# A change to a kernel

A Trainium2 kernel in Tile for eight cores. Each change is traced through the code before it is run; then its result is given, and at the end why.

## The inputs

From the reference program:

~~~python
kernel_name = 'mk_adaln_d1_jaxref_r8_ee359a'
~~~

The reference program's inputs, by name, type and shape, before any split over the cores:

~~~text
L0_attn_x: bfloat16 [4, 256, 512]
L0_attn_Wq: bfloat16 [512, 512]
L0_attn_Wk: bfloat16 [512, 128]
L0_attn_Wv: bfloat16 [512, 128]
L0_attn_Wo: bfloat16 [512, 512]
L0_ffn_w12: bfloat16 [1024, 512]
L0_ffn_b12: bfloat16 [1024]
L0_ffn_w3: bfloat16 [512, 512]
L0_ffn_b3: bfloat16 [512]
L0_c: bfloat16 [4, 512]
L0_wmod: bfloat16 [512, 3072]
~~~

## The kernel

This version passes the check below.

~~~python
import numpy as np
import ml_dtypes
import concourse.bass as bass
from concourse import mybir
from concourse.libnrt import (
    TRN2_NUM_CORES_PER_NODE,
    PhysicalAddress,
    get_dma_mask_from_physical,
    logical_to_physical_core_id,
)
A = mybir.ActivationFunctionType
O = mybir.AluOpType
BF = mybir.dt.bfloat16
F32 = mybir.dt.float32
CORES = ("core_a", "core_b", "hbm")
GROUPS = [list(range(8))]
def input_shard_spec():
    return {
        "L0_attn_x": (("core_a", "core_b"), None, None),
        "L0_ffn_w12": (CORES, None),
        "L0_ffn_w3": (CORES, None),
        "L0_wmod": (None, CORES),
    }
def _consts():
    inv = 1.0 / 10000.0 ** (np.arange(0, 16, 2) / 16.0)
    rot = np.zeros((128, 128), np.float32)
    for j in range(4):
        b = 32 * j
        for r in range(8):
            for a, c in ((r, r), (r + 24, r), (r + 8, r + 8), (r + 16, r + 8),
                         (r + 8, r + 16), (r + 16, r + 16), (r, r + 24), (r + 24, r + 24)):
                rot[b + a, b + c] = 1.0
    perm = np.zeros((2, 128, 256), np.float32)
    rest = np.zeros((2, 128, 256 + 128 + 128), np.float32)
    for h in range(2):
        order = [np.arange(64) + 64 * blk for blk in (h, 1 - h, 3 - h, 2 + h)]
        t0 = np.concatenate(order[:2])
        t1 = np.concatenate(order[2:])
        tok = np.concatenate([t0, t1])
        ang = tok[None, :] * inv[:, None]
        cos, sin = np.cos(ang), np.sin(ang)
        rest[h, :, 0:256] = np.tile(np.concatenate([cos, cos, sin, -sin], 0), (4, 1))
        for k, t in enumerate((t0, t1)):
            perm[h, t - 128 * k, 128 * k + np.arange(128)] = 1.0
            rest[h, :, 256 + 64 * k:320 + 64 * k] = t[:, None] <= t[None, :64]
        rest[h, :, 384:512] = rot
    return perm.astype(ml_dtypes.bfloat16), rest.astype(ml_dtypes.bfloat16)
def kernel(tc, ins, outs):
    E = mybir.EngineType
    with (
        tc.sbuf_pool(name="sb", bufs=1) as sb,
        tc.psum_pool(name="ps", bufs=1) as ps,
        tc.manual_schedule(engines={E.PE, E.Activation, E.DVE, E.Pool, E.SP}),
    ):
        _body(tc, ins, outs, sb, ps)
def _body(tc, ins, outs, sb, ps):
    nc = tc.nc
    E = mybir.EngineType
    pe, dve, act, pool, sp = nc.tensor, nc.vector, nc.scalar, nc.gpsimd, nc.sync
    ins = {k: v[tuple(slice(None) for _ in v.shape)] for k, v in ins.items()}
    x, out = ins["L0_attn_x"], outs[0][:, :, :]
    cperm, crest = _consts()
    cperm = nc.inline_tensor(cperm, name="adaln_perm")
    crest = nc.inline_tensor(crest, name="adaln_rest")
    def T(name, shape, dt=BF, **kw):
        return sb.tile(shape, dt, name=name, **kw)
    def S(name, dt=F32):
        return ps.tile([128, 2, 512 if dt is F32 else 1024], dt, tag="S", bufs=2, name=name)
    def OB(name, shape, dt=F32):
        return ps.tile(list(shape), dt, tag="o", bufs=2, name=name)
    def TB(name, shape, dt=F32):
        return ps.tile(list(shape), dt, tag="t", bufs=2, name=name)
    ones = T("ones", [128, 512])
    onef = T("onef", [128, 1], F32)
    eps = T("eps", [128, 1], F32)
    vz = T("vz", [128, 2, 8, 48])
    oz = T("oz", [128, 48])
    every = T("every", [128, 7, 512])
    ident = T("ident", [128, 128])
    sel = T("sel", [8, 8, 128])
    c16 = T("c16", [16, 128])
    wm = T("wm", [128, 4, 384])
    x01 = T("x01", [128, 2, 512])
    xt = [x01[:, k, :] for k in range(2)]
    pmt = T("pmt", [128, 256])
    cst = T("cst", [128, 512])
    wk = T("wk", [128, 4, 128])
    wv = T("wv", [128, 4, 128])
    wq = [T(f"wq{s}", [128, 4, 256]) for s in range(2)]
    wo = T("wo", [128, 4, 512])
    w12s = T("w12s", [128, 512])
    w3s = T("w3s", [64, 512])
    b12 = T("b12", [1, 1024])
    b3 = T("b3", [1, 512])
    kp = "(c p) f -> p c f"
    wmd = ins["L0_wmod"].rearrange(kp, p=128)
    wqd = ins["L0_attn_Wq"].rearrange(kp, p=128)
    sp.dma_start(out=x01[:], in_=x[0].rearrange("(k p) f -> p k f", p=128))
    sp.dma_start(out=c16[:], in_=ins["L0_c"].rearrange("b (c p) -> (b c) p", p=128))
    sp.dma_start(out=wm[:, 0:2], in_=wmd[:, 0:2])
    sp.dma_start(out=wm[:, 2:4], in_=wmd[:, 2:4])
    pid = sp.partition_id()
    h01 = pid % 2
    sp.dma_start(out=pmt[:], in_=cperm[bass.ds(h01, 1), :, :].rearrange("o p f -> (o p) f"))
    sp.dma_start(out=wq[0][:], in_=wqd[:, :, 0:256])
    act.preload_act_table(A.Silu)
    rope = cst[:, 0:256]
    mask = [cst[:, 256:320], cst[:, 320:384]]
    rotP = cst[:, 384:512]
    perm = [pmt[:, 0:128], pmt[:, 128:256]]
    dve.memset(ones[:], 1.0)
    pool.affine_select(out=ident[:], in_=ones[:, 0:128], pattern=[[-1, 128]], compare_op=O.is_equal,
                       fill=0.0, base=0, channel_multiplier=1)
    pool.memset(eps[:], 1e-5)
    pool.memset(onef[:], 1.0)
    pool.memset(vz[:], 0.0)
    pool.memset(oz[:], 0.0)
    pool.memset(oz[:, 16:32], 1.0)
    pool.tensor_copy(sel[:], ident[0:8, 0:8].unsqueeze(2).to_broadcast([8, 8, 128]))
    early = S("early")
    def warm(n, cols=512):
        for _ in range(n):
            pe.matmul(early[:, 0, 0:cols], ones[:, 0:128], ones[:, 0:cols], start=True, stop=True)
    warm(4)
    sc16 = T("sc16", [16, 128])
    sct = T("sct", [128, 4, 4])
    act.activation(sc16[:], c16[:], A.Silu)
    act.preload_act_table_set("natural_log_exp_and_others")
    act.dma_start(out=wk[:], in_=ins["L0_attn_Wk"].rearrange(kp, p=128))
    pool.memset(every[:], 0.0)
    warm(1)
    warm(1, 192)
    pct = TB("pct", (128, 16), BF)
    pe.transpose(pct[:], sc16[:], ident[0:16, 0:16])
    mv = [T(f"mv{k}", [128, 2], F32) for k in range(3)]
    rs = [T(f"rs{k}", [128, 1], F32) for k in range(3)]
    hn = [T(f"hn{k}", [128, 512]) for k in range(2)]
    def stats(k, srcs):
        st = T(f"st{k}", [128, len(srcs), 6], F32)
        for i, src in enumerate(srcs):
            dve.bn_stats(st[:, i, :], src)
        dve.bn_aggr(mv[k][:], st[:].rearrange("p n s -> p (n s)"))
    def norm_x(k):
        dve.tensor_scalar(hn[k][:], xt[k][:], mv[k][:, 0:1], rs[k][:, 0:1], op0=O.subtract, op1=O.mult)
    stats(0, [xt[0][:]])
    dve.tensor_copy(sct[:], pct[:].rearrange("p (b c) -> p c b", b=4))
    warm(1)
    warm(1, 128)
    pm = TB("pm", (128, 3, 4))
    def pm_mm(k):
        for j in range(3):
            pe.matmul(pm[:, j, :], wm[:, k, 128 * j:128 * (j + 1)], sct[:, k, :], start=k == 0 and j == 0, stop=k == 3,
                      skip_group_check=True)
    pm_mm(0)
    pm_mm(1)
    pm_mm(2)
    pm_mm(3)
    warm(1)
    warm(1, 256)
    wk2 = T("wk2", [128, 4, 8, 2, 16])
    wk5 = wk[:].rearrange("p c (g d) -> p c g d", g=8)
    msend = T("msend", [128, 8, 3], F32)
    st1 = T("st1", [128, 1, 6], F32)
    dve.bn_stats(st1[:, 0, :], xt[1][:])
    for h in range(2):
        dve.tensor_scalar(msend[:].rearrange("p (b h) j -> p b h j", h=2)[:, :, h, :],
                          pm[:].rearrange("p j b -> p b j"), 1.0, None, op0=O.mult)
    dve.bn_aggr(mv[1][:], st1[:].rearrange("p n s -> p (n s)"))
    act.activation(rs[0][:], mv[0][:, 1:2], A.Ln, bias=eps[:, 0:1])
    act.activation(rs[1][:], mv[1][:, 1:2], A.Ln, bias=eps[:, 0:1])
    act.activation(rs[0][:], rs[0][:], A.Exp, scale=-0.5)
    act.activation(rs[1][:], rs[1][:], A.Exp, scale=-0.5)
    norm_x(0)
    norm_x(1)
    dve.tensor_copy(wk2[:], wk5.unsqueeze(3).to_broadcast([128, 4, 8, 2, 16]))
    act.copy(cst[0:1, 0:1], msend[0:1, 0, 0:1])
    sp.dma_start(out=cst[:], in_=crest[bass.ds(h01, 1), :, :].rearrange("o p f -> (o p) f"))
    sp.dma_start(out=wq[1][:], in_=wqd[:, :, 256:512])
    sp.dma_start(out=wv[:], in_=ins["L0_attn_Wv"].rearrange(kp, p=128))
    sp.dma_start(out=w12s[:], in_=ins["L0_ffn_w12"])
    sp.dma_start(out=w3s[:], in_=ins["L0_ffn_w3"])
    wod = ins["L0_attn_Wo"].rearrange("(s a i d) f -> s i a d f", s=2, a=8, i=2, d=16)
    for s in range(2):
        for i in range(2):
            sp.dma_start(out=wo[:, 2 * s + i, :], in_=wod[s, i])
    sp.dma_start(out=b12[:], in_=ins["L0_ffn_b12"].unsqueeze(0))
    sp.dma_start(out=b3[:], in_=ins["L0_ffn_b3"].unsqueeze(0))
    modr = T("modr", [128, 8, 3], F32)
    with tc.collective(replica_groups=GROUPS, shared_outs=[modr[:]], sems=1) as cc:
        (recv,) = cc.sems
        inc = cc.remote_dma_broadcast_einops(modr[:], msend[:], remote_sem=recv, rearrange="R p S f -> S p R f")
        cc.wait_inc(recv, inc, acquire=[modr[:]])
    mod = modr[:].rearrange("p r j -> p (r j)")
    sa, ca, ga, sb_, cb, gb = (mod[:, 4 * i:4 * i + 4] for i in range(6))
    wq2 = T("wq2", [128, 4, 2, 4, 4, 2, 16])
    wq6 = [w[:].rearrange("p c (j i d) -> p c i j d", j=4, i=4) for w in wq]
    wkd = wk2[:].rearrange("p c (s j) a d -> p c s (j a d)", s=2)
    wqd_ = wq2[:].rearrange("p c s i j a d -> p c s i (j a d)")
    def dupq(eng, c, s):
        eng.tensor_copy(wq2[:, c, s], wq6[s][:, c].unsqueeze(3).to_broadcast([128, 4, 4, 2, 16]))
    phT = [OB("phT", (128, 2, 256), BF) for _ in range(2)]
    phf = [phT[f // 2][:, f % 2, :] for f in range(4)]
    for k in range(2):
        for f in range(4):
            pe.transpose(phf[f][:, 128 * k:128 * (k + 1)], hn[k][:, 128 * f:128 * (f + 1)], perm[k])
        warm(1, 256)
    warm(1, 256)
    ca1 = T("ca1", [128, 4], F32)
    hT = T("hT", [128, 4, 256])
    dve.tensor_scalar(ca1[:], ca, 1.0, None, op0=O.add)
    cb1 = T("cb1", [128, 4], F32)
    sg = T("sg", [128, 2, 4], F32)
    ab = T("ab", [128, 2, 4], F32)
    gc = T("gc", [128, 8])
    gT = T("gT", [8, 128])
    gbc = []
    gab = mod.rearrange("p (k f) -> p k f", f=4)[:, 2:6:3, :]
    def mod_h(eng, f):
        if eng is act:
            act.activation(hT[:, f, :], phf[f], A.Identity, scale=ca1[:, f:f + 1], bias=sa[:, f:f + 1])
        else:
            dve.tensor_scalar(hT[:, f, :], phf[f], ca1[:, f:f + 1], sa[:, f:f + 1], op0=O.mult, op1=O.add)
    def gate_rows(n, where):
        pg = where("pg", (128, 512))
        for f in range(4):
            pe.matmul(pg[:, 128 * f:128 * (f + 1)], sel[:, 4 * n + f, :], gT[:], start=True, stop=True)
        g = T(f"gbc{n}", [128, 512])
        gbc.append(g)
        return lambda eng: (eng.copy if eng is act else eng.tensor_copy)(g[:], pg[:])
    mod_h(dve, 0)
    mod_h(act, 2)
    mod_h(dve, 1)
    mod_h(act, 3)
    dve.tensor_scalar(sg[:], gab, 0.0, 0.5, op0=O.is_ge, op1=O.subtract)
    dupq(pool, 1, 0)
    dupq(dve, 0, 0)
    dve.tensor_tensor(ab[:], gab, sg[:], op=O.mult)
    dupq(dve, 2, 0)
    dve.scalar_tensor_tensor(gc[:].rearrange("p (k f) -> p k f", k=2), ab[:], 0.125, sg[:], op0=O.max, op1=O.mult)
    dupq(pool, 3, 0)
    pool.tensor_scalar(cb1[:], cb, 1.0, None, op0=O.add)
    kcs = T("kcs", [128, 2, 256])
    krT = T("krT", [128, 2, 256])
    qT = [T(f"qT{s}", [128, 4, 128]) for s in range(2)]
    qown = hT[:].rearrange("p c (k t) -> p c k t", k=2)[:, :, :, 0:64]
    rq = rope.rearrange("p (k t) -> p k t", k=2)[:, :, 0:64].unsqueeze(1).to_broadcast([128, 2, 2, 64])
    pk = [None, None]
    pq = [[None, None], [None, None]]
    forder = (0, 2, 1, 3)
    zorder = (0, 1, 2, 3)
    def k_mm(s):
        pk[s] = OB("pk", (128, 256))
        for n, c in enumerate(forder):
            pe.matmul(pk[s][:], wkd[:, c, s], hT[:, c, :], start=n == 0, stop=n == 3)
    def k_rope(s):
        dve.tensor_tensor(kcs[:, s, :], pk[s][:], rope, op=O.mult)
    def k_rot(s):
        pr = OB("pr", (128, 256))
        pe.matmul(pr[:], rotP, kcs[:, s, :], start=True, stop=True)
        if s:
            dve.tensor_copy(krT[:, s, :], pr[:])
        else:
            act.copy(krT[:, s, :], pr[:])
    def q_mm(s, b, ap):
        for i in range(2):
            for n, c in enumerate(forder):
                pe.matmul(ap[:, 128 * i:128 * i + 128].rearrange("p (k t) -> p k t", k=2), wqd_[:, c, s, 2 * b + i],
                          qown[:, c], start=n == 0, stop=n == 3)
        pq[s][b] = ap
    def q_rope(s, b):
        dve.tensor_tensor(qT[s][:, 2 * b:2 * b + 2, :].rearrange("p i (k t) -> p i k t", k=2),
                          pq[s][b].rearrange("p (i k t) -> p i k t", i=2, k=2), rq, op=O.mult)
    k_mm(0)
    k_rope(0)
    pqa = S("pqa")
    q_mm(0, 0, pqa[:, 0, 0:256])
    q_rope(0, 0)
    q_mm(0, 1, early[:, 1, 0:256])
    q_rope(0, 1)
    k_rot(0)
    pgt = TB("pgt", (8, 128), BF)
    pe.transpose(pgt[:], gc[:], ident[:])
    dve.tensor_scalar(gT[:], pgt[:], 4.0, None, op0=O.mult)
    k_mm(1)
    dupq(dve, 2, 1)
    dupq(dve, 3, 1)
    k_rope(1)
    gdram = nc.dram_tensor("gate_row", (512,), BF)[:]
    sp.dma_start(out=gdram.rearrange("(f p) -> f p", f=4), in_=gT[4:8, :])
    gbc1 = (T("gbc1", [128, 512]))
    sp.dma_start(out=gbc1[:], in_=gdram.unsqueeze(0).to_broadcast([128, 512]))
    et = {}
    oT = T("oT", [128, 2, 256])
    lnl = T("lnl", [128, 2, 256], F32)
    def scores0(u):
        s, j0 = divmod(2 * u, 4)
        t0 = S("t0")
        for d in range(2):
            j = j0 + d
            r = slice(32 * j, 32 * j + 32)
            pe.matmul(t0[:, d, :], krT[r, s, 0:128], qT[s][r], start=True, stop=True, tile_position=(32 * j, 0))
        e0 = T("e0", [128, 8, 128], bufs=4)
        act.activation(e0[:].rearrange("p (d i) t -> p d (i t)", d=2), t0[:], A.Exp, scale=0.25)
        et[u] = [e0]
    def scores1(u):
        s, j0 = divmod(2 * u, 4)
        t1 = [TB("t1", (128, 256)) for _ in range(2)]
        for d in range(2):
            j = j0 + d
            r = slice(32 * j, 32 * j + 32)
            pe.matmul(t1[d][:], krT[r, s, 128:256], qT[s][r, :, 64:128], start=True, stop=True,
                      tile_position=(32 * j, 0))
        e1 = T("e1", [128, 8, 64], bufs=4)
        for d in range(2):
            act.activation(e1[:, 4 * d:4 * d + 4, :].rearrange("p i t -> p (i t)"), t1[d][:], A.Exp, scale=0.25)
        et[u].append(e1)
    def mask0(u, eng=dve):
        e0 = et[u][0]
        eng.tensor_tensor(e0[:, :, 0:64], e0[:, :, 0:64], mask[0].unsqueeze(1).to_broadcast([128, 8, 64]), op=O.mult)
    def mask1(u, eng=dve):
        e1 = et[u][1]
        eng.tensor_tensor(e1[:], e1[:], mask[1].unsqueeze(1).to_broadcast([128, 8, 64]), op=O.mult)
    def pvs(s, kts=(0, 1), ws=(0, 1)):
        for kt in kts:
            for w in ws:
                for hh in range(2):
                    z = slice(16 - 16 * hh, 48 - 16 * hh)
                    for j in range(4):
                        ek = et[2 * s + j // 2][kt]
                        o = oL[s][w][32 * j:32 * j + 32, :].rearrange("p (i q) -> p i q", i=2)
                        i0 = 4 * (j % 2) + 2 * hh
                        lhsT = oz[:, z] if w else vz[:, kt, 4 * s + j, z]
                        pe.matmul(o[:, :, 64:128] if kt else o, lhsT, ek[:, i0:i0 + 2, :],
                                  start=kt == 0 and hh == 0 and (s == 1 or w == 0), stop=kt == 1 and hh == 1,
                                  tile_position=(0, 32 * j), skip_group_check=True)
    def log_sum(s):
        act.activation(lnl[:, s, :], oL[s][1], A.Ln)
    def norm(s):
        rl = T("rl", [128, 256], F32, bufs=2)
        for i in range(2):
            c = slice(128 * i, 128 * i + 128)
            act.activation(rl[:, c], lnl[:, s, c], A.Exp, scale=-1.0)
            dve.tensor_tensor(oT[:, s, c], oL[s][0][:, c], rl[:, c], op=O.mult)
    def check_sq(s):
        act.activation(sq[:, s, :], lnl[:, s, :], A.Square)
    def check_exp(s):
        act.activation(sq[:, s, :], sq[:, s, :], A.Exp, scale=0.022, accum_out=okc[:, s:s + 1])
    wog = T("wog", [128, 4, 512])
    w3g = T("w3g", [128, 4, 512])
    bcol = T("bcol", [128, 8], F32)
    b3g = T("b3g", [1, 512])
    for c in range(2):
        dupq(pool, c, 1)
    scores0(0)
    scores1(0)
    pq1 = [OB("pq1", (128, 256)), None]
    q_mm(1, 0, pq1[0][:])
    q_rope(1, 0)
    k_rot(1)
    scores0(1)
    mask0(0, pool)
    pq1[1] = S("pq1")
    q_mm(1, 1, pq1[1][:, 0, 0:256])
    q_rope(1, 1)
    scores1(1)
    mask1(0, pool)
    gate_rows(0, OB)(dve)
    scores0(2)
    pv = OB("pv", (128, 2, 128))
    for k in range(2):
        for c in range(4):
            pe.matmul(pv[:, k, :], hT[:, c, 128 * k:128 * (k + 1)], wv[:, c, :], start=c == 0, stop=c == 3)
    scores1(2)
    scores0(3)
    mask0(1)
    mask1(1)
    dve.tensor_copy(vz[:, :, :, 16:32], pv[:].rearrange("p k (g d) -> p k g d", g=8))
    mask0(2)
    pw = OB("pw", (128, 768), BF)
    for c in range(4):
        pe.transpose(pw[:, 128 * c:128 * (c + 1)], w12s[:, 128 * c:128 * (c + 1)], ident[:])
    for c in range(4):
        pe.transpose(pw[:, 512 + 64 * c:512 + 64 * (c + 1)], w3s[:, 128 * c:128 * (c + 1)], ident[0:64, 0:64])
    for c in range(2):
        pool.tensor_tensor(wog[:, c, :], wo[:, c, :], gbc[0][:], op=O.mult)
    wsend = T("wsend", [128, 768])
    dve.tensor_copy(wsend[:], pw[:])
    wall = T("wall", [128, 8, 768])
    with tc.collective(replica_groups=GROUPS, shared_outs=[wall[:]], sems=1) as cc:
        (recv,) = cc.sems
        inc = cc.remote_dma_broadcast_einops(wall[:], wsend[:], remote_sem=recv, repeat="R p f -> S p R f")
        cc.wait_inc(recv, inc, acquire=[wall[:]])
    w12T = wall[:, :, 0:512].rearrange("p r (c m) -> p r c m", c=4)
    w3T = wall[:, :, 512:768].rearrange("p r (c n) -> p r c n", c=4)
    for c in range(2, 3):
        pool.tensor_tensor(wog[:, c, :], wo[:, c, :], gbc[0][:], op=O.mult)
    def w3_gate(eng, c):
        eng.tensor_tensor(w3g[:, c, :].rearrange("p (r n) -> p r n", r=8), w3T[:, :, c, :],
                          gbc1[:].rearrange("p (r n) -> p r n", r=8), op=O.mult)
    for c in range(3):
        w3_gate(pool, c)
    oLt = [OB("oL", (128, 2, 256)) for _ in range(2)]
    oL = [[oLt[0][:, 0, :], oLt[0][:, 1, :]], [oLt[1][:, 0, :], S("l1")[:, 0, 0:256]]]
    mask1(2)
    scores1(3)
    pvs(0)
    px = [TB("px", (128, 256)) for _ in range(2)]
    def x_mm(px):
        for b in range(2):
            pe.matmul(px[b][0:64, :], perm[0][:, 0:64], xt[0][:, 256 * b:256 * (b + 1)], start=True, stop=False,
                      skip_group_check=True)
            pe.matmul(px[b][64:128, :], perm[1][:, 0:64], xt[1][:, 256 * b:256 * (b + 1)], start=True, stop=False,
                      skip_group_check=True)
    def wo_mm(px, c, stop=False, bs=(0, 1)):
        for b in bs:
            pe.matmul(px[b][:], oT[:, c // 2, 128 * (c % 2):128 * (c % 2) + 128], wog[:, c, 256 * b:256 * (b + 1)],
                      start=False, stop=stop, skip_group_check=True)
    okc = T("okc", [128, 2], F32)
    bad = T("bad", [1, 1], mybir.dt.int32)
    sq = T("sq", [128, 2, 256], F32)
    pc = []
    def check_sum():
        pc.append(OB("pc", (1, 1)))
        for s in range(2):
            pe.matmul(pc[0][:], okc[:, s:s + 1], onef[:], start=s == 0, stop=s == 1)
    def check_flag():
        dve.tensor_scalar(bad[:], pc[0][:], 3.7e32, 0.0, op0=O.is_le, op1=O.is_equal)
        return nc.values_load(bad[0:1, 0:1], engines=[E.PE, E.Activation, E.DVE], min_val=0, max_val=1)
    mask0(3)
    mask1(3)
    dve.tensor_tensor(wog[:, 3, :], wo[:, 3, :], gbc[0][:], op=O.mult)
    dve.tensor_tensor(b3g[:], b3[:], gbc1[0:1, :], op=O.mult)
    pvs(1, (0,))
    log_sum(0)
    pvs(1, (1,), (1,))
    norm(0)
    check_sq(0)
    log_sum(1)
    pvs(1, (1,), (0,))
    x_mm(px)
    wo_mm(px, 0)
    wo_mm(px, 1)
    norm(1)
    check_exp(0)
    check_sq(1)
    check_exp(1)
    for b in range(2):
        wo_mm(px, 2, bs=(b,))
        wo_mm(px, 3, True, bs=(b,))
    def safe_attention():
        pmx = TB("pmx", (128, 128), BF)
        nm = T("nm", [128, 256], F32)
        pe.transpose(pmx[:], cst[:, 256:384], ident[:])
        dve.memset(nm[0:64, 128:256], -1e30)
        dve.memset(nm[64:128, 0:128], 0.0)
        dve.tensor_scalar(nm[0:64, 0:128], pmx[0:64, :], 1.0, 1e30, op0=O.subtract, op1=O.mult)
        dve.tensor_scalar(nm[64:128, 128:256], pmx[64:128, :], 1.0, 1e30, op0=O.subtract, op1=O.mult)
        on = T("on", [128, 2, 2, 4, 2, 16])
        for h in range(32):
            s, j, hh, ii = h // 16, h // 4 % 4, h // 2 % 2, h % 2
            r = slice(32 * j, 32 * j + 32)
            p = S("psafe")
            pe.matmul(p[:, 0, 0:256], qT[s][r, h % 4, :], krT[r, s, :], start=True, stop=True,
                      tile_position=(32 * j, 0))
            sm = T("sm", [128, 256], F32, bufs=2)
            mx = T("mx", [128, 1], F32, bufs=2)
            ls = T("ls", [128, 1], F32, bufs=2)
            es = T("es", [128, 256], bufs=2)
            eT = T("eT", [128, 2, 128], bufs=2)
            dve.tensor_tensor(sm[:], p[:, 0, 0:256], nm[:], op=O.add)
            dve.reduce_max(mx[:], sm[:], axis=mybir.AxisListType.X)
            dve.tensor_scalar(mx[:], mx[:], -0.25, None, op0=O.mult)
            act.activation(es[:], sm[:], A.Exp, scale=0.25, bias=mx[:, 0:1], accum_out=ls[:])
            pT = TB("pT", (128, 2, 128), BF)
            for kt in range(2):
                pe.transpose(pT[:, kt, :], es[:, 128 * kt:128 * kt + 128], ident[:])
            dve.tensor_copy(eT[:], pT[:])
            po = OB("po", (128, 16))
            for kt in range(2):
                pe.matmul(po[:], eT[:, kt, :], vz[:, kt, 4 * s + j, 16:32], start=kt == 0, stop=kt == 1)
            dve.reciprocal(ls[:], ls[:])
            dve.tensor_scalar(on[:, s, ii, j, hh, :], po[:], ls[:, 0:1], None, op0=O.mult)
        for s in range(2):
            for ii in range(2):
                pT = TB("pT", (128, 2, 128), BF)
                pe.transpose(pT[:, 0, :], on[:, s, ii].rearrange("p j h d -> p (j h d)"), ident[:])
                dve.tensor_copy(oT[:, s, 128 * ii:128 * ii + 128], pT[:, 0, :])
    res = T("res", [128, 512])
    def rest(px, guarded):
        pz0 = S("pz")
        pz1 = S("pz")
        pz = [[(p[:, 0, 128 * i:128 * i + 128], i == 0) for i in range(2)] for p in (pz0, pz1)]
        def warm2(n, cols=512):
            for _ in range(n):
                pe.matmul(pz0[:, 0, 0:cols], ones[:, 0:128], ones[:, 0:cols], start=True, stop=True)
        warm2(1)
        flag = None
        if guarded:
            check_sum()
            pb = OB("pb", (128, 16), BF)
            for r in range(8):
                pe.transpose(pb[:, 2 * r:2 * r + 1], b12[0:1, 128 * r:128 * (r + 1)], ident[0:1, 0:1])
        warm2(4)
        h2 = T("h2", [128, 512])
        stats(2, [px[b][:] for b in range(2)])
        nm2 = T("nm2", [128, 1], F32)
        act.activation(rs[2][:], mv[2][:, 1:2], A.Ln, bias=eps[:, 0:1])
        act.activation(rs[2][:], rs[2][:], A.Exp, scale=-0.5)
        h2T = T("h2T", [128, 4, 128])
        if guarded:
            flag = check_flag()
            dve.tensor_copy(bcol[:], pb[:, 0:16:2])
        dve.scalar_tensor_tensor(nm2[:], mv[2][:, 0:1], -1.0, rs[2][:], op0=O.mult, op1=O.mult)
        dve.tensor_scalar(h2[:, 0:256], px[0][:], mv[2][:, 0:1], rs[2][:, 0:1], op0=O.subtract, op1=O.mult)
        act.activation(h2[:, 256:512], px[1][:], A.Identity, scale=rs[2][:, 0:1], bias=nm2[:, 0:1])
        act.preload_act_table(A.Silu)
        ph2 = [OB("ph2", (128, 2, 128), BF) for _ in range(2)]
        pf2 = [ph2[f // 2][:, f % 2, :] for f in range(4)]
        def z_mm(u, cs, halves=(0, 1)):
            for c in cs:
                for i in halves:
                    pe.matmul(pz[u][i][0], w12T[:, u + 4 * i, c, :], h2T[:, c, :], start=c == 0 and pz[u][i][1],
                              stop=c == 3, skip_group_check=True)
        for f in range(4):
            pe.transpose(pf2[f], h2[:, 128 * f:128 * (f + 1)], ident[:])
        for b in range(2):
            pe.matmul(px[b][:], ones[0:1, 0:128], b3g[:, 256 * b:256 * b + 256], start=False, stop=False,
                      skip_group_check=True)
        for f in zorder:
            if f == 9:
                act.activation(h2T[:, f, :], pf2[f], A.Identity, scale=cb1[:, f:f + 1], bias=sb_[:, f:f + 1])
            else:
                dve.tensor_scalar(h2T[:, f, :], pf2[f], cb1[:, f:f + 1], sb_[:, f:f + 1], op0=O.mult, op1=O.add)
        if guarded:
            w3_gate(dve, 3)
        x4T = T("x4T", [128, 4, 128])
        def x4(u, mid=lambda: None):
            sil = T("sil", [128, 128], F32, bufs=2)
            act.activation(sil[:], pz[u][0][0], A.Silu, bias=bcol[:, u:u + 1])
            mid()
            dve.scalar_tensor_tensor(x4T[:, u, :], pz[u][1][0], bcol[:, u + 4:u + 5], sil[:], op0=O.add,
                                     op1=O.mult)
        def w3_mm(u):
            for b in range(2):
                pe.matmul(px[b][:], x4T[:, u, :], w3g[:, u, 256 * b:256 * b + 256], start=False, stop=u == 3,
                          skip_group_check=True)
        for c in range(2):
            z_mm(0, (c,))
            z_mm(1, (c,))
        z_mm(0, (2, 3))
        x4(0)
        z_mm(1, (2, 3))
        x4(1)
        pa = OB("pz", (128, 256))
        pz.append([(pa[:, 0:128], True), (pa[:, 128:256], False)])
        z_mm(2, range(4))
        x4(2)
        pz.append([(OB("pz", (128, 256))[:, 0:128], True), (S("pz")[:, 0, 0:128], True)])
        z_mm(3, range(4), (0,))
        x4(3, lambda: z_mm(3, range(4), (1,)))
        for u in range(4):
            w3_mm(u)
        dve.tensor_copy(res[:, 0:256], px[0][:])
        act.copy(res[:, 256:512], px[1][:])
        return flag
    flag = rest(px, True)
    with tc.If(flag > 0):
        safe_attention()
        px = [TB("px", (128, 256)) for _ in range(2)]
        x_mm(px)
        for c in range(4):
            wo_mm(px, c, c == 3)
        rest(px, False)
    pieces = [slice(0, 16), slice(16, 32), slice(32, 64), slice(64, 96), slice(96, 128)]
    with tc.collective(replica_groups=GROUPS, shared_outs=[every[:]], sems=len(pieces)) as cc:
        recv = cc.sems
        for arm in tc.SwitchCoreId([E.Pool], n=2 * TRN2_NUM_CORES_PER_NODE):
            rank = arm.logical % 8
            root = logical_to_physical_core_id(arm.logical - rank, arm.node_id_4, trn_type="TRN2")
            if rank:
                pa = PhysicalAddress.from_phys(root)
                mask_e = get_dma_mask_from_physical(arm.pa.phys, root)
                for n, p in enumerate(pieces):
                    cc.remote_dma(every[p, rank - 1, :], res[p, :], remote_sem=recv[n], pid=pa.pnc,
                                  routing_id=pa.rid, dma_engine_mask=mask_e)
            else:
                cc.wait_entry_barrier(synchronizes=[])
                total = 0
                for r in range(1, 8):
                    src = logical_to_physical_core_id(arm.logical + r, arm.node_id_4, trn_type="TRN2")
                    total += bin(get_dma_mask_from_physical(src, root)).count("1")
                for n, p in enumerate(pieces):
                    cc.wait_inc(recv[n], total, acquire=[every[p]])
    act.dma_start(out=out[0, 0:64, :], in_=res[0:64, :])
    act.dma_start(out=out[0, 192:256, :], in_=res[64:128, :])
    def store(eng, odd, p):
        row = p.start + (64 if odd else (128 if p.start >= 64 else 0))
        eng.dma_start(out=out[0 if odd else 1:4, row:row + p.stop - p.start, :].rearrange("b p f -> p b f"),
                      in_=every[p, 0 if odd else 1:7:2, :])
    store(sp, True, pieces[0])
    store(sp, True, pieces[1])
    store(pool, False, slice(0, 32))
    store(sp, True, pieces[2])
    store(pool, False, pieces[2])
    store(act, True, pieces[3])
    store(pool, False, pieces[3])
    store(sp, True, pieces[4])
    store(act, False, pieces[4])
~~~

## The check

Each version is built for the chip and then run in the instruction-level simulator with its race detector on. The run must end, and the outputs must be finite and agree with the reference within bounds. A version can fail by a data race, a semaphore race, a deadlock, NaN or inf, wrong values, a read of memory that it has not written, or a refusal by the build. The simulator fills memory that was never written with NaN and refuses most reads of bytes that still belong to an earlier tile. Tile gives a tile its slot at its first write; tiles of one tag take their slots in the order in which the code first writes them, while other ready work may be reordered; a deadlock over slots is found when the kernel is built.

## Change 1, to the kernel above

~~~diff
--- before.py
+++ after.py
@@ -99,6 +99,7 @@
     sp.dma_start(out=c16[:], in_=ins["L0_c"].rearrange("b (c p) -> (b c) p", p=128))
     sp.dma_start(out=wm[:, 0:2], in_=wmd[:, 0:2])
     sp.dma_start(out=wm[:, 2:4], in_=wmd[:, 2:4])
+    sp.dma_start(out=wk[:], in_=ins["L0_attn_Wk"].rearrange(kp, p=128))
     pid = sp.partition_id()
     h01 = pid % 2
     sp.dma_start(out=pmt[:], in_=cperm[bass.ds(h01, 1), :, :].rearrange("o p f -> (o p) f"))
@@ -116,7 +117,7 @@
     pool.memset(vz[:], 0.0)
     pool.memset(oz[:], 0.0)
     pool.memset(oz[:, 16:32], 1.0)
-    pool.tensor_copy(sel[:], ident[0:8, 0:8].unsqueeze(2).to_broadcast([8, 8, 128]))
+    pool.memset(every[:].bitcast(F32), 0.0)
     early = S("early")
     def warm(n, cols=512):
         for _ in range(n):
@@ -126,8 +127,6 @@
     sct = T("sct", [128, 4, 4])
     act.activation(sc16[:], c16[:], A.Silu)
     act.preload_act_table_set("natural_log_exp_and_others")
-    act.dma_start(out=wk[:], in_=ins["L0_attn_Wk"].rearrange(kp, p=128))
-    pool.memset(every[:], 0.0)
     warm(1)
     warm(1, 192)
     pct = TB("pct", (128, 16), BF)
@@ -140,9 +139,10 @@
         for i, src in enumerate(srcs):
             dve.bn_stats(st[:, i, :], src)
         dve.bn_aggr(mv[k][:], st[:].rearrange("p n s -> p (n s)"))
-    def norm_x(k):
-        dve.tensor_scalar(hn[k][:], xt[k][:], mv[k][:, 0:1], rs[k][:, 0:1], op0=O.subtract, op1=O.mult)
-    stats(0, [xt[0][:]])
+    def norm_x(eng, k, c):
+        eng.tensor_scalar(hn[k][:, c], xt[k][:, c], mv[k][:, 0:1], rs[k][:, 0:1], op0=O.subtract, op1=O.mult)
+    st = T("st", [128, 2, 6], F32)
+    dve.bn_stats(st[:, 0, :], xt[0][:])
     dve.tensor_copy(sct[:], pct[:].rearrange("p (b c) -> p c b", b=4))
     warm(1)
     warm(1, 128)
@@ -160,18 +160,20 @@
     wk2 = T("wk2", [128, 4, 8, 2, 16])
     wk5 = wk[:].rearrange("p c (g d) -> p c g d", g=8)
     msend = T("msend", [128, 8, 3], F32)
-    st1 = T("st1", [128, 1, 6], F32)
-    dve.bn_stats(st1[:, 0, :], xt[1][:])
+    dve.bn_stats(st[:, 1, :], xt[1][:])
+    for k in range(2):
+        dve.bn_aggr(mv[k][:], st[:, k, :])
     for h in range(2):
-        dve.tensor_scalar(msend[:].rearrange("p (b h) j -> p b h j", h=2)[:, :, h, :],
-                          pm[:].rearrange("p j b -> p b j"), 1.0, None, op0=O.mult)
-    dve.bn_aggr(mv[1][:], st1[:].rearrange("p n s -> p (n s)"))
+        dve.tensor_copy(msend[:].rearrange("p (b h) j -> p b h j", h=2)[:, :, h, :],
+                        pm[:].rearrange("p j b -> p b j"))
     act.activation(rs[0][:], mv[0][:, 1:2], A.Ln, bias=eps[:, 0:1])
     act.activation(rs[1][:], mv[1][:, 1:2], A.Ln, bias=eps[:, 0:1])
     act.activation(rs[0][:], rs[0][:], A.Exp, scale=-0.5)
     act.activation(rs[1][:], rs[1][:], A.Exp, scale=-0.5)
-    norm_x(0)
-    norm_x(1)
+    norm_x(dve, 0, slice(0, 512))
+    norm_x(pool, 1, slice(256, 512))
+    norm_x(dve, 1, slice(0, 256))
+    pool.tensor_copy(sel[:], ident[0:8, 0:8].unsqueeze(2).to_broadcast([8, 8, 128]))
     dve.tensor_copy(wk2[:], wk5.unsqueeze(3).to_broadcast([128, 4, 8, 2, 16]))
     act.copy(cst[0:1, 0:1], msend[0:1, 0, 0:1])
     sp.dma_start(out=cst[:], in_=crest[bass.ds(h01, 1), :, :].rearrange("o p f -> (o p) f"))
~~~

### Trace

1. Hunk by hunk.
 - The `wk` load is added to the SP queue, between the second `wm` load and `partition_id()`.
 - `sel` copy leaves the early Pool block. In its place stands a memset of `every[:].bitcast(F32)`.
 - The old ACT `wk` DMA and the old bf16 memset of `every` are deleted.
 - `norm_x` takes an engine and a column slice. `stats(0, ...)` becomes a direct `bn_stats` into a new tile `st` of [128,2,6] F32.
 - `st1` goes. Both `bn_aggr` calls now follow the second `bn_stats`. The `msend` writes become `tensor_copy`.
 - `hn[1]` is written half by Pool and half by DVE. The `sel` copy follows on Pool.

2. The `wk` load. The new line is `sp.dma_start(out=wk[:], in_=ins["L0_attn_Wk"].rearrange(kp, p=128))`, with the deleted line's output and input. Could SP refuse it? SP and ACT both issue HWDGE DMAs, and the transfer is plain, with no transpose in it. The old issue was already HWDGE, so a cast would not have been available there either. The descriptor count is small: 128 partitions with 4 runs of 128 elements is 512 runs over 16 engines, 32 each, against the 65,535 limit that the Trainium skill's DMA page states. The one reader is `dve.tensor_copy(wk2[:], wk5...)`, later in program order, so the load is the recorded writer and the reader waits for its completion. Nothing else writes `wk`. The load itself waits on nothing, so SP is not held before `pmt` or `wq[0]`.

3. The ACT queue without that DMA. Its order is the Silu preload, Silu of `c16`, preload of the set holding exp and ln, then the two Ln activations. No data wait went with the removed DMA except the one that `wk2` takes on `wk`, which now points at the SP transfer.

4. The memset of `every`. The shape is [128,7,512] in bf16, so the F32 view is [128,7,256]: 7168 bytes per partition either way. Are all bytes covered? 7·512·2 = 7168 and 7·256·4 = 7168. A row is 1024 bytes, so each row starts on a 4-byte boundary relative to the tile, and tiles are padded well beyond 4 bytes. An F32 zero is all-zero bits, hence bf16 zeros. Pool writes SBUF here, not PSUM. The bytes are later written by remote DMAs within a collective naming `shared_outs=[every[:]]`, and read by the stores. The memset sits earlier in program order than both, as before, and the view names the same storage, so its dependency remains.

5. Does any rank read `every` unwritten? Ranks other than 0 receive nothing there and execute the stores anyway, such as `store(sp, True, pieces[0])`. The memset still runs on every core before them, and covers all 128 partitions and all 7 rows.

6. `sel` moved. Who reads it first? `gate_rows(0, OB)(dve)`, where PE uses `sel[:, 4 * n + f, :]`, far below the new line. The write precedes that read in program order, so PE gets a wait on Pool. The input `ident[0:8, 0:8]` comes from the Pool `affine_select` several instructions earlier. The skill's GPSIMD page warns that successive Pool instructions do not bar one core from another. Here partitions 0–7 are read and written, all core 0's, and `affine_select` writes those same partitions on the same core.

7. Could Pool's new position cause a cycle? Pool's order is now: `affine_select`, memsets of eps, onef, vz, oz, oz, every; then `norm_x(pool, 1, ...)`, `sel`, and later `dupq(pool, 1, 0)`. `norm_x` on Pool waits for `mv[1]` (DVE) and `rs[1]` (ACT). ACT's Ln waits for `eps`, which is before it on Pool, and for `bn_aggr`. DVE's `bn_aggr` waits for the `x01` load and, by queue order, for `sct`, which waits for PE's `pct`, which needs `ident` (earlier on Pool) and `sc16` (ACT, before Ln). `msend` waits for `pm`, which needs `wm` and `sct`. Every edge leads to something earlier on its queue, so no cycle.

8. The statistics tile. `bn_stats(st[:, 0, :], xt[0][:])` writes six values; `bn_stats(st[:, 1, :], xt[1][:])` writes the next six. Trip k=0: `bn_aggr(mv[0][:], st[:, 0, :])`, a [128,6] operand, the same shape as the old `p (n s)` with n=1. Trip k=1 takes `st[:, 1, :]`. Each aggregate reads only its own half, so the two token tiles do not mix. Both follow their writers on DVE; a same-engine read after write needs a semaphore per the skill's vector page, and Tile tracks that read. Does `st` clash with the local `st` in `stats`? That one is named `st2` on its only remaining call, `stats(2, ...)`, and the local variable shadows nothing used there. SBUF use hardly changes.

9. `msend`. The output view `[:, :, h, :]` is [128,4,3]; the input `p j b -> p b j` of `pm` is [128,4,3]. The PSUM source is F32 and the output F32, so a copy gives the value that multiplying by 1.0 gave. h=0 and h=1 together fill all eight rows. DVE reads `pm` only after the `pm_mm(3)` writes; one PSUM input is legal.

10. `norm_x`. Call one: DVE, `hn[0][:, 0:512]`. Call two: Pool, `hn[1][:, 256:512]` from `xt[1][:, 256:512]`. Call three: DVE, `hn[1][:, 0:256]`. Together 512+256+256 columns cover both tiles. Is Pool's operand set legal? Input, output and both [128,1] F32 scalars are in SBUF; `mv` and `rs` are SBUF tiles, and both scalars share one dtype. Pool touches no PSUM. The Trainium skill does not name pointer scalars for Pool's form, which leaves a little doubt about the build. Writers on two engines touch disjoint columns, bytes 0–511 and 512–1023 per partition, so no overlap.

11. The reader of `hn[1]`: `pe.transpose(phf[f][:, 128 * k:...], hn[k][:, 128 * f:128 * (f + 1)], perm[k])`. For k=1, f=0 and 1 read DVE's half, f=2 and 3 Pool's half. Both writes precede in program order, so PE waits on each. The shared-port lock between DVE and Pool only delays; it is released when the instruction ends.

12. Weighing. No wait is lost, no byte is left unwritten, and shapes match. The riskiest new access is Pool's write of `hn[1][:, 256:512]`, closed by the transpose that reads that same tile by name, later in program order. What remains is a small chance that the build objects to the Pool scalars or to the bitcast. The forecast is that the version passes.

Verdict before the run: it passes the check (chance of passing: 90 in 100).

### Result

The version passed the check.

## Why change 1 passed

A near version read memory that it had not written, or went out of bounds:

~~~text
concourse.bass_interp.WorkerFailure: Worker process crashed during simulation: 3 (exit code 1), 5 (exit code 1), 6 (exit code 1), 7 (exit code 1), 8 (exit code 1)
Worker 3 raised RuntimeError: Attempt to read data for sbuf tensor every_107 (id: 11) accessed memory that's uninitialized
(The other workers' errors are in this exception's `raised`, and on stderr.)
~~~

From that version to this one:

~~~diff
--- before.py
+++ after.py
@@ -118,4 +118,5 @@
     pool.memset(oz[:], 0.0)
     pool.memset(oz[:, 16:32], 1.0)
+    pool.memset(every[:].bitcast(F32), 0.0)
     early = S("early")
     def warm(n, cols=512):
~~~

The weak place is the zeroing of `every`. The change deletes `pool.memset(every[:], 0.0)` and must put something in its place. In the last collective, cores with nonzero `rank` send `res[p, :]` into the root's `every`, and nothing sends into theirs. Yet stores such as `store(sp, True, pieces[0])` stand after the switch and run on every core, reading `every[p, ...]`. On those cores the memset is the buffer's sole writer.

The line that keeps this right is `pool.memset(every[:].bitcast(F32), 0.0)`. Its F32 view is [128, 7, 256], 7168 bytes per partition, the same as 7·512 bf16 elements, and a zero word is two bf16 zeros. It precedes the stores in program order under the same tile name, so they are ordered after it.

The near version differs by that single line. Its message names the tensor, `every_107`, with a read of "uninitialized" memory; that the read is one of these stores on a non-root core is likely, since the message does not name the instruction. The deciding rule, that unwritten memory may as a rule not be read, comes from the check and the message; that those cores have no other writer comes from the code.

The trace in hindsight. Step 5 decided it: "Ranks other than 0 receive nothing there and execute the stores anyway", and the memset covers them. Step 4's byte count recounts correctly at 7168.

Step 4's "its dependency remains" does not show what orders the root's memset before the peers' remote writes; `shared_outs=[every[:]]`, which names the buffer to the collective, belongs there. Step 12 ranked the Pool half of `hn[1]` as riskiest, whereas the near run failed on `every`. The result settles for the build the doubts about the Pool pointer scalars and the bitcast. It does not settle them for the chip, which was not run.

To carry over. When a change deletes or moves the memset of a buffer that remote cores fill, list which cores receive no data and still read it, and check that an earlier write covers all its bytes on those cores.
